# A change to a kernel

A Trainium2 kernel in raw Bass. Each change is traced through the code before it is run; then its result is given, and at the end why.

## The inputs

From the reference program:

~~~python
kernel_name = 'mk_gnn_ffn_d1_gnn_r8_a1a64c'
~~~

The reference program's inputs, by name, type and shape:

~~~text
x: float32 [12500, 256]
src: int32 [212500]
dst: int32 [212500]
edge_attr_32: float32 [212500, 32]
L0_gnn_W_down: float32 [64, 256]
L0_gnn_b_down: float32 [64]
L0_gnn_W_time: float32 [64, 32]
L0_gnn_b_time: float32 [64]
L0_gnn_W_fusion: float32 [64, 128]
L0_gnn_b_fusion: float32 [64]
L0_gnn_W_up: float32 [256, 64]
L0_gnn_b_up: float32 [256]
L0_ffn_sW1: float32 [256, 256]
L0_ffn_sb1: float32 [256]
L0_ffn_sW2: float32 [256, 128]
L0_ffn_sb2: float32 [128]
L0_ffn_sW3: float32 [128, 256]
L0_ffn_sb3: float32 [256]
L0_ffn_eW1: float32 [4, 256, 128]
L0_ffn_eb1: float32 [4, 128]
L0_ffn_eW2: float32 [4, 128, 64]
L0_ffn_eb2: float32 [4, 64]
L0_ffn_eW3: float32 [4, 64, 256]
L0_ffn_eb3: float32 [4, 256]
L0_ffn_gW: float32 [256, 4]
L0_ffn_gb: float32 [4]
~~~

## The kernel

This version passes the check below. Parts that the changes do not touch are left out, as marked.

~~~python
from contextlib import ExitStack
import concourse.bass as bass
import numpy as np
from concourse import mybir
P = 128
TILES_A_GROUP = 2
GROUPS_A_STEP = 4
GROUPS_A_SET = 104
SETS = 8
BLOCK = 3
NODES_A_BUCKET = 256
def weight_columns(d, a, ed, sh1, sh2, e, h1, h2, out):
    k = d // P
    return {
        "wd": (P, (k, a)), "wt": (3 * ed + 1, (3 * a,)), "wf_node": (2 * a, (2 * a,)), "wf_time": (a, (a,)), "wu": (a + 1, (d,)),
        "w1": (P, (k, sh1)), "we1": (P, (e, k, h1)), "w2": (P, (k, sh2)), "w3": (P, (out,)), "we2": (P, (e, h2)),
        "we3": (P, (e // 2, out)), "b3": (9 * (e + 1), (out,)), "b3_part": (9 * (e + 1), (3,)), "spread": (9 * (e + 1), (e // 2, P)), "wg": (P, (k, e)), "bg": (P, (e,)),
        "b_d": (2 * a, (1,)), "b_f": (2 * a, (1,)), "b_1": (P, (k,)), "b_2": (P, (1,)), "b_e1": (P, (e,)), "b_e2": (P, (e // 2,)),
    }
def gnn_ffn(nc, x, src_e, src_g, attr, weights, dims, out):
    f32r, f16, u16 = mybir.dt.float32r, mybir.dt.float16, mybir.dt.uint16
    f32, bf16, i32 = mybir.dt.float32, mybir.dt.bfloat16, mybir.dt.int32
    ALU, ACT, AX = mybir.AluOpType, mybir.ActivationFunctionType, mybir.AxisListType
    N, D = x.shape
    D, A, ED, SH1, SH2, E_, H1, H2, OUT = dims
    NT = -(-N // P)
    ET = src_e.shape[1]
    GT, GS, GP = TILES_A_GROUP, GROUPS_A_STEP, GROUPS_A_SET
    G = GT * P
    NGR = ET // GT
    TS = GT * GS
    NS = ET // TS
    SPS = GP // GS
    assert NGR == SETS * GP and NS == SETS * SPS
    HB = NODES_A_BUCKET // P
    NB = -(-NT // HB)
    SH = NODES_A_BUCKET.bit_length() - 1
    RG = (G + NB * (BLOCK - 1)) // BLOCK
    assert RG <= P and NB + 2 <= P
    SETS_OF_PART = (2, 3, 3)
    SETS_OF_SORT = (1, 2, 2, 2, 1)
    NPARTS, NSORTS = len(SETS_OF_PART), len(SETS_OF_SORT)
    set_cuts = [sum(SETS_OF_PART[:k]) for k in range(NPARTS + 1)]
    sort_cuts = [sum(SETS_OF_SORT[:k]) for k in range(NSORTS + 1)]
    parts = [(set_cuts[k] * SPS, set_cuts[k + 1] * SPS) for k in range(NPARTS)]
    part_of = [k for k, (s0, s1) in enumerate(parts) for _ in range(s0, s1)]
    ng = [(s1 - s0) * GS for s0, s1 in parts]
    CH, CL, CR = 128, 3, 1
    CSH = CH.bit_length() - 1
    loads = [-(-(n * RG // CH + NB) // CL) for n in ng]
    n_ch = [n * CL for n in loads]
    assert CL == 3 and max(n_ch) + CL < 500
    offs_at = [sum(n_ch[:k]) for k in range(NPARTS)]
    ONE, MID, LOW, LO, PW = A, A + 2, 2 * A + 2, 3 * A + 2, 3 * A + 4
    ROW = BLOCK * PW
    SW = A + 1
    BW = HB * SW
    Z = 16
    ENDS = CH // Z
    NSMALL = Z.bit_length() - 1
    NZ = NSMALL + ENDS
    ZERO_ROWS = 64
    assert NB + CL - 1 <= ZERO_ROWS
    ONES_AT = 3 * ED
    TN = 4
    NG = -(-NT // TN)
    K = D // P
    assert (A, D, H1, H2, E_, SH1, SH2, OUT) == (64, 256, 128, 64, 4, 256, 128, 256)
    EPS = 1e-5
    BIG = float(1 << 17)
    nt = [min(TN, NT - TN * g) for g in range(NG)]
    rows = [[min(P, N - (TN * g + t) * P) for t in range(nt[g])] for g in range(NG)]
    tables = [nc.dram_tensor(f"table{k}", (n * CH, ROW), bf16, kind="Internal").ap() for k, n in enumerate(n_ch)]
    fused_dram = nc.dram_tensor("fused_node", (NG * A, TN * P), f32, kind="Internal").ap()
    x_ln = nc.dram_tensor("x_ln", (NG * P, TN * D), f32, kind="Internal").ap()
    with ExitStack() as ctx:
        def sb(name, shape, dt):
            return ctx.enter_context(nc.sbuf_tensor(name, shape, dt))
        def sem(name):
            return ctx.enter_context(nc.semaphore(name))
        NATTR, NPAY, NROWS, NTB, NSLOT, NXA, NIB = 3, 3, 7, 4, 3, 3, 4
        s_w, s_src, s_src_g, s_src_rest, s_zero_ends = sem("s_w"), sem("s_src"), sem("s_src_g"), sem("s_src_rest"), sem("s_zero_ends")
        s_attr = [sem(f"s_attr{i}") for i in range(NATTR)]
        s_scatter = [sem(f"s_scatter{i}") for i in range(NROWS)]
        s_fused_out = [sem(f"s_fused_out{i}") for i in range(2)]
        s_fused_in = [sem(f"s_fused_in{i}") for i in range(2)]
        s_table = [sem(f"s_table{i}") for i in range(NTB)]
        s_x = [sem(f"s_x_in{i}") for i in range(NXA)]
        s_xln = [sem(f"s_xln{i}") for i in range(2)]
        s_xln_in = [sem(f"s_xln_in{i}") for i in range(2)]
        s_out = [sem(f"s_out{i}") for i in range(2)]
        s_iota, s_zeros, s_const, s_narrow, s_attr_one, s_units = sem("s_iota"), sem("s_zeros"), sem("s_const"), sem("s_narrow"), sem("s_attr_one"), sem("s_units")
        s_hi, s_lo_all, s_keys, s_one = sem("s_hi"), sem("s_lo_all"), sem("s_keys"), sem("s_one")
        s_in_bucket, s_bucket_ps, s_size, s_size_ps = sem("s_in_bucket"), sem("s_bucket_ps"), sem("s_size"), sem("s_size_ps")
        s_sort, s_code_ps, s_codes = sem("s_sort"), sem("s_code_ps"), sem("s_codes")
        s_z, s_high, s_less_high, s_mid, s_less_mid, s_low, s_lo = (sem(f"s_{n}") for n in ("z", "high", "less_high", "mid", "less_mid", "low", "lo"))
        s_slot, s_begun, s_dest_ps, s_dest, s_moved, s_rows = (sem(f"s_{n}") for n in ("slot", "begun", "dest_ps", "dest", "moved", "rows"))
        s_b3, s_w1 = sem("s_b3"), sem("s_w1")
        s_hot, s_sum_ps, s_added = sem("s_hot"), sem("s_sum_ps"), sem("s_added")
        s_stat_a, s_mv_a, s_sd_a, s_rs_a = sem("s_stat_a"), sem("s_mv_a"), sem("s_sd_a"), sem("s_rs_a")
        s_xn_a, s_xs_a, s_xt_ps, s_xt_a = sem("s_xn_a"), sem("s_xs_a"), sem("s_xt_ps"), sem("s_xt_a")
        s_down, s_nf_a, s_fuse_a, s_fused_a = sem("s_down"), sem("s_nf_a"), sem("s_fuse_a"), sem("s_fused_a")
        s_minus_half, s_w5_zero, s_w5_one, s_fused_one = sem("s_minus_half"), sem("s_w5_zero"), sem("s_w5_one"), sem("s_fused_one")
        s_mean, s_ntf_ps, s_ntf_t, s_fuse_ps = sem("s_mean"), sem("s_ntf_ps"), sem("s_ntf_t"), sem("s_fuse_ps")
        s_pre, s_fused, s_up, s_x1 = sem("s_pre"), sem("s_fused"), sem("s_up"), sem("s_x1")
        s_stat, s_mv, s_var_eps, s_rs, s_xn = sem("s_stat"), sem("s_mv"), sem("s_var_eps"), sem("s_rs"), sem("s_xn")
        s_y_ps, s_yt, s_yt_top, s_yt_high, s_yt_low = sem("s_y_ps"), sem("s_yt"), sem("s_yt_top"), sem("s_yt_high"), sem("s_yt_low")
        s_gate_ps, s_logits, s_gm, s_ge, s_top = sem("s_gate_ps"), sem("s_logits"), sem("s_gm"), sem("s_ge"), sem("s_top")
        s_exp_gap, s_weigh, s_w5, s_w5_ps, s_w5_t = sem("s_exp_gap"), sem("s_weigh"), sem("s_w5"), sem("s_w5_ps"), sem("s_w5_t")
        s_hid_ps, s_hid, s_spread, s_mul = sem("s_hid_ps"), sem("s_hid"), sem("s_spread"), sem("s_mul")
# ... lines 111 to 132 left out
        HIGH_BITS = -(1 << 12)
        we3 = views["we3"]
        b3, b3_part = views["b3"], views["b3_part"]
        S = 9 * (E_ + 1)
# ... lines 137 to 143 left out
        below = sb("below", [P, P], f32)
        step_back = sb("step_back", [P, P], f32)
        minus_ident = sb("minus_ident", [P, P], bf16)
        ones_bf = sb("ones_bf", [P, P], bf16)
        pick_bucket = sb("pick_bucket", [P, 2 * P - 1], bf16)
        eps_col = sb("eps_col", [P, 1], f32)
        real_col = sb("real_col", [P, 1], f32)
        big_col = sb("big_col", [P, 1], f32)
        end_col = sb("end_col", [P, 1], f32)
        zeroed_col = sb("zeroed_col", [P, 1], f32)
        first_rank = sb("first_rank", [P, E_], f32)
        SUMS = (NB + 1) * BW
        sums_all = sb("sums", [P, max(SUMS, Z * ROW // 2)], f32)
        sums = sums_all[:, 0:SUMS]
        offs = sb("offs", [1, sum(n_ch)], i32)
        load_rows = sb("load_rows", [1, sum(loads)], i32)
        tot_i = sb("tot_i", [1, 1], i32)
        last_load = sb("last_load", [1, 1], f32)
        ARENA = 32640
        arena = sb("arena", [P, ARENA], f32)
        top = [0]
        def carve(shape, dt, partitions=P):
            free = int(np.prod(shape))
            words = free if dt in (f32, i32) else (free + 1) // 2
            a = arena[0:partitions, top[0]:top[0] + words]
            top[0] += words
            assert top[0] <= ARENA, top[0]
            if dt != f32:
                a = a.bitcast(dt)[:, 0:free]
            if len(shape) == 1:
                return a
            names = "abcd"[:len(shape)]
            return a.rearrange(f"p ({' '.join(names)}) -> p {' '.join(names)}",
                               **dict(zip(names[1:], shape[1:])))
        hi = carve([ET], bf16)
        lo = carve([ET], bf16)
        codes = carve([NGR, GT, 2], f16)
        keys = carve([G, SETS], u16, GP)
        idx_key = carve([G], f32, GP)
        NGM, NCM = max(ng), max(n_ch)
        cnt_i = carve([NGM], i32)
        n_blocks = carve([NGM], f32)
        blocks_to = carve([NGM], f32)
        zeros_row = carve([NGM], f32)
        place = cnt_i.bitcast(f32)
        begin = [carve([n, 2], f16) for n in ng]
        hop = [carve([n, 2], bf16) for n in ng]
        col_i = carve([2], i32)
        col_f = carve([6], f32)
        iota_end = carve([ENDS], f32)
        ceil_add = carve([NSMALL + 1], i32)
        ceil_shift = carve([NSMALL + 1], i32)
        unit_scale = carve([NSMALL + 1], f32)
# ... lines 197 to 201 left out
        zero_v = carve([ENDS], f32)
        zero_idx = [carve([NSMALL + ENDS], i32) for _ in range(NPARTS)]
        iota_chunk = carve([max(NCM, BLOCK * P)], f32)
        started = carve([NCM], bf16)
        SM = max(SETS_OF_SORT)
# ... lines 207 to 212 left out
        TC = CL * CR * BLOCK
# ... lines 214 to 218 left out
        iota_lo = carve([NODES_A_BUCKET], bf16)
        shared_from = top[0]
        tab = [carve([CL, CR, ROW], bf16) for _ in range(NTB)]
        hot = [carve([TC, NODES_A_BUCKET], bf16), w_all[:, w1_at:w1_at + TC * NODES_A_BUCKET // 2].bitcast(bf16).rearrange("p (t c) -> p t c", c=NODES_A_BUCKET)]
        loop_from = top[0]
        top[0] = shared_from
        W1_PIECES = 8
        b3_high = carve([OUT], bf16, S)
# ... lines 227 to 229 left out
        w1_top = carve([(w1_end - w1_at) // W1_PIECES], f32)
        top[0] = shared_from
        src_i = carve([ET], i32)
        src_j = carve([ET], i32)
        in_bucket = [carve([NGM, GT], bf16) for _ in range(NIB)]
        assert top[0] <= loop_from
        idx_i = carve([G], i32, GP)
        srcg_i = carve([SETS, G], i32, GP)
        used_0 = top[0]
        top[0] = loop_from
        xa = [carve([D], f32) for _ in range(NXA)]
        xn_a = carve([D], f32)
        xs_a = carve([D], f32)
        xt_a = [carve([K, P], f32) for _ in range(2)]
        nf_a = carve([P], f32)
        fused_a = [carve([P], f32) for _ in range(2)]
        stat_a = carve([6], f32)
        mv_a = [carve([2], f32) for _ in range(2)]
        sd_a = carve([1], f32)
        rs_a = [carve([1], f32) for _ in range(2)]
        rs_one = [carve([1], f32) for _ in range(2)]
        shift_a = [carve([1], f32) for _ in range(2)]
        used_1 = top[0]
        top[0] = 0
        cnt = carve([TN], f32)
        rcnt = carve([TN], f32)
        ntf = carve([TN, A], f32)
        ntf_t = carve([TN * P], f32, A)
        fused_in = [carve([TN * P], f32, A) for _ in range(2)]
        pre = carve([TN * P], f32, A)
        fused = carve([TN * P], f32, A + 1)
        xs = [carve([TN, D], f32) for _ in range(2)]
        x1 = [carve([TN, D], f32) for _ in range(2)]
        xn = carve([TN, D], f32)
        stat = carve([TN, 6], f32)
        mv = carve([TN, 2], f32)
        var_eps = carve([TN], f32)
        minus_half = carve([TN], f32)
        rs = carve([TN], f32)
        yt = carve([K, TN * P], f32)
        yt_top = carve([K, TN * P], f32)
        h1 = carve([K, TN * P], f32)
# ... lines 272 to 275 left out
        lg = carve([TN, E_], f32)
        gm = carve([TN], f32)
        ge = carve([TN, E_], f32)
        sel1 = carve([TN, E_], f32)
        sel2 = carve([TN, E_], f32)
        sc = carve([TN, E_], f32)
        m1 = carve([TN], f32)
        m2 = carve([TN], f32)
        mt = carve([TN], f32)
        wa = carve([TN], f32)
        wb = carve([TN], f32)
        w4 = carve([TN, E_], f32)
        w4_high = carve([TN, E_], bf16)
        w4_rest = carve([TN, E_], f32)
        w4_mid = carve([TN, E_], bf16)
        w5 = carve([TN, 3, 3, E_ + 1], f32)
        w5_t = carve([TN * P], bf16, S)
        o = [carve([TN, D], f32) for _ in range(2)]
        assert max(used_0, used_1, top[0]) <= ARENA, (used_0, used_1, top[0])
        moved = ctx.enter_context(nc.psum_tensor("moved", [P, 4 * 512], f32))
        bank = [moved[:, 512 * i:512 * (i + 1)] for i in range(4)] + [ctx.enter_context(nc.psum_tensor(f"bank{i}", [P, 512], f32)) for i in range(4, 8)]
        def b3d(a, n, m):
            return a.unsqueeze(2).to_broadcast([a.shape[0], n, m])
        def b3r(a, n, m):
            return a.unsqueeze(1).to_broadcast([a.shape[0], n, m])
        def pairs(a, n):
            return a.rearrange("p (c u) -> p c u", u=2).unsqueeze(1).to_broadcast([P, n, a.shape[1] // 2, 2])
        def each_pair(a, n):
            return a.unsqueeze(2).to_broadcast([P, a.shape[1], n // 2, 2])
        def in_pairs(a):
            return a.rearrange("p t (c u) -> p t c u", u=2)
        zsrc = sums_all[:].bitcast(bf16)
        idx_f = iota_chunk[0:GP, 0:G]
        SIZE = {name: i + 1 for i, name in enumerate((
            "cnt", "halved", "n_blocks", "blocks_to", "rows_i", "chunks_i", "rows_f", "chunks", "first", "row0", "begin", "place", "placed", "started", "hop_f", "hop0", "hop1",
            "raised", "units_i", "odd", "units_f", "units", "unplaced", "zero_idx_small", "end", "zero_f", "zero_v", "zero_idx", "offs", "total", "half", "half_f", "load_rows"))}
        SIZE_PS = {name: i + 1 for i, name in enumerate(("begin", "hop", "offs"))}
        def size_no(k, name):
            return k * len(SIZE) + SIZE[name]
        def size_ps_no(k, name):
            return k * len(SIZE_PS) + SIZE_PS[name]
        STAGES = []
        for k in range(1, G.bit_length()):
            STAGES.append((1 << (k - 1), True))
            STAGES += [(1 << d, False) for d in range(k - 2, -1, -1)]
        NST = len(STAGES)
        MIDDLE = ("split", "runs", "blocks", "places")
        SORT_STEPS = 2 * NST + len(MIDDLE) + 1
        def middle_ops(b):
            n = SETS_OF_SORT[b]
            return (2, 3 + n, 4, 4 + n)
        def sort_ops(b):
            return 4 * NST + sum(middle_ops(b)) + 1
        def sort_no(b):
            return sum(sort_ops(q) for q in range(b))
        sort_windows = [None, (1, 20), (29, 72), (81, 124), (133, 174)]
        assert all(w is None or w[1] % 2 == 0 and w[1] + 2 * SETS_OF_SORT[b] < sort_cuts[b] * SPS for b, w in enumerate(sort_windows))
        sort_at, code_at = {}, {}
        for b in range(1, NSORTS):
# ... lines 335 to 340 left out
        def code_no(b, q):
            return sort_cuts[b] + q + 1
        node_at = {}
        NODE_STEPS = {"load": 0, "stats": 1, "root": 2, "inverse": 3, "normed": 4, "keep_x": 5, "transposes": 5, "evacuate": 5, "down": 6, "down_relu": 6, "fuse": 7, "keep": 7, "store": 8}
        PAIRED = ("down", "down_relu", "fuse", "keep", "store")
        assert NT % 2 == 0 and TN % 2 == 0 and 2 * A == P
        for a in range(NT):
            for name, k in NODE_STEPS.items():
                if name in PAIRED and a % 2 == 0:
                    continue
                node_at.setdefault(1 + 2 * a + k, []).append((a, name))
        bucket_at, sizes_at, ends_at = {}, {}, {}
        SIZE_CUTS = (0, 8, 13, 25, 29)
        size_steps = SIZE_CUTS[-1]
        at = 2
        for k in range(1, NPARTS):
            for b in range(NB):
                bucket_at.setdefault(at + b // 4, []).append((k, b))
            at += -(-NB // 4) + 1
            for i in range(len(SIZE_CUTS) - 1):
                sizes_at[at] = (k, i)
                at += 1
        assert at < parts[0][1]
        for k in range(NPARTS):
            first = 2 if k == 0 else max(q for q in sizes_at if sizes_at[q][0] == k) + 1
            last = min([q for q in sizes_at if sizes_at[q][0] == k + 1] + [parts[0][1] + 2])
            for r in range(NZ):
                ends_at.setdefault(first + r * (last - first) // NZ, []).append((k, r))
        b3_at = 4
        w1_pieces_at = {6 + 2 * c: c for c in range(W1_PIECES)}
        sum_first = [sum(loads[:k]) for k in range(NPARTS)]
        N_LOADS = sum(loads)
        LAST = NPARTS - 1
        turn_at = {}
        for k in range(LAST):
            start, stop = parts[k + 1][0] + 4, parts[k + 1][1] + 1
            n_turns = loads[k] + 2
            for i in range(n_turns):
                turn_at.setdefault(start + i * (stop - start) // n_turns, []).append((k, i - 1))
        last_turns = [(LAST, n) for n in range(-1, loads[LAST] + 1)]
        n_steps = max(NS + 2, max(node_at) + 1)
        ZB, SB, MB = 4, (5, 6), 7
        moved8 = moved[:].rearrange("p (s c) -> p s c", c=256)
        z = bank[ZB][:, :].rearrange("p (t a) -> p t a", a=A)
        dest_ps = bank[MB][:, 400:400 + GS]
        def part_of_pay(s, c0, n):
            return pay[s % NPAY][:, :, c0:c0 + n]
        def upper(s, c0, n):
            return pay[s % NPAY].bitcast(bf16)[:, :, 2 * c0 + 1:2 * (c0 + n):2]
        def scattered(n):
            return 16 * (n // NROWS + 1)
        def sum_bank(t, c):
            return bank[SB[t % 2]][:, c * BW:(c + 1) * BW]
        def bucket_tiles(k):
            return hi[:, parts[k][0] * TS:parts[k][1] * TS]
        BX, BO, BH, BS, BG = (0, 1), (2, 3), (4, 5), 6, 7
        U = {name: i for i, name in enumerate(("h1_0", "h1_1", "e1_0", "e1_1", "h2", "e1_2", "e2_0", "e1_3", "e2_1"))}
        TOP, WEIGH = 15, 9
        def hid_no(g, name):
            return 9 * g + U[name] + 1
        def half(i, t):
            return bank[i[t // 2]][:, (t % 2) * D:(t % 2 + 1) * D]
        def full_tiles(g):
            return sum(r == P for r in rows[g])
        def landed(g, per_group):
            return sum(per_group(q) for q in range(g % 2, g + 1, 2)) * 16
        def x_dmas(g):
            return (full_tiles(g) > 0) + (full_tiles(g) < nt[g])
        def turn_loads(k, n):
            if n == -1:
                return range(min(NTB - 1, loads[k]))
            return range(n + NTB - 1, min(n + NTB, loads[k]))
        def sync_program(e):
            e.dma_start(src_i, src_e).then_inc(s_src, 16)
            e.dma_start(w_all[:], weights).then_inc(s_w, 16)
            def load_attr(n):
                if n >= NATTR:
                    e.wait_ge(s_z, n - NATTR + 1)
                e.dma_start(attr_in[n % NATTR][0:ONES_AT], attr[:, n, :, :]).then_inc(s_attr[n % NATTR], 16)
            row_reg = e.alloc_register("row")
            def load_table(k, n):
# ... lines 422 to 426 left out
                if n == 0:
                    for g in range(parts[k][1] * GS - NROWS, parts[k][1] * GS):
                        e.wait_ge(s_scatter[g % NROWS], scattered(g))
                    e.wait_ge(s_zero_ends, 16 * NZ * (k + 1))
                e.reg_load(row_reg, load_rows[0:1, t:t + 1])
                row = e.snap(row_reg, min_val=0, max_val=(loads[k] - 1) * CL * CH)
                e.dma_start(tab[t % NTB], tables[k][bass.ds(row, CL * CH), :].rearrange("(c p r) w -> p c r w", p=P, r=CR)).then_inc(s_table[t % NTB], 16)
            for n in range(NATTR):
                load_attr(n)
            for step in range(n_steps):
# ... lines 437 to 441 left out
                for a, name in node_at.get(step, []):
                    g, t = a // TN, a % TN
                    if name == "load":
                        if a >= NXA:
                            e.wait_ge(s_xs_a, a - NXA + 1)
                        else:
                            e.wait_ge(s_lo_all, 1)
                            e.wait_ge(s_keys, 4)
# ... lines 450 to 461 left out
            def load_xs(g):
                if g >= 2:
                    e.wait_ge(s_x1, landed_x1(g - 2))
                e.dma_start(xs[g % 2][:, 0:nt[g], :].rearrange("p t d -> p (t d)"), x_ln[g * P:(g + 1) * P, 0:nt[g] * D]).then_inc(s_xln_in[g % 2], 16)
                if g >= 2:
                    e.wait_ge(s_pre, g - 1)
                e.dma_start(fused_in[g % 2][:, 0:nt[g] * P], fused_dram[g * A:(g + 1) * A, 0:nt[g] * P]).then_inc(s_fused_in[g % 2], 16)
            def landed_x1(g):
                return 2 * (g + 1)
# ... lines 471 to 489 left out
        def tensor_program(e):
            def count_bucket(k, b):
                i = k * NB + b
                e.wait_ge(s_in_bucket, i + 1)
                if b == 0 and k:
                    e.wait_ge(s_size, size_no(k - 1, "load_rows"))
                for j in range(GT):
                    mm = e.matmul(bank[SB[0]][:, 0:ng[k]], pick_bucket[:, P - 1 - b:2 * P - 1 - b], in_bucket[i % NIB][:, 0:ng[k], j], start=b == 0 and j == 0, stop=b == NB - 1 and j == GT - 1)
                mm.then_inc(s_bucket_ps, 1)
            def sizes(k, phase):
# ... lines 500 to 507 left out
                if phase == 2:
                    e.wait_ge(s_size, size_no(k, "hop_f"))
                    e.wait_ge(s_size, size_no(k, "started"))
                    e.matmul(ps[0:1, 500:501], end_col[:], col_f[:, 2:3], start=True, stop=True)
                    e.matmul(ps[0:1, 0:n_ch[k]], ones_bf[0:NB + 1, 0:1], started[0:NB + 1, 0:n_ch[k]], start=True, stop=True).then_inc(s_size_ps, 1)
            def turn_codes(b, q):
                e.wait_ge(s_sort, sort_no(b + 1))
                n = SETS_OF_SORT[b]
                code = sort_t[0][:, 0:G * n].rearrange("p (i s) -> p i s", s=n)
                for j in range(GT):
                    mm = e.transpose(bank[MB][:, j * GP:(j + 1) * GP], code[:, j * P:(j + 1) * P, q], ident[0:GP, 0:GP])
                mm.then_inc(s_code_ps, 1)
            def features(s):
                e.wait_ge(s_attr[s % NATTR], 16 * (s // NATTR + 1))
                if s:
                    e.wait_ge(s_low, s)
                for q in range(3):
                    w = min(3, TS - 3 * q) * A
                    mm = e.matmul(bank[ZB][:, q * 3 * A:q * 3 * A + w], attr_in[s % NATTR][0:ONES_AT + 1, q, :], wt[:, 0:w], start=q == 0, stop=True, skip_group_check=True)
                mm.then_inc(s_z, 1)
# ... lines 528 to 540 left out
            def take_off(s, c0):
                return e.matmul(z, minus_ident[:], upper(s, c0, A), start=False, stop=True, skip_group_check=True)
            def find_rows(s):
                k = part_of[s]
                if s == parts[k][0]:
                    e.wait_ge(s_size, size_no(k, "hop1"))
                e.wait_ge(s_begun, s + 1)
                for a in range(GS):
                    for h in range(2):
                        mm = e.matmul(dest_ps[:, a:a + 1], begun[s % NSLOT][:, a, :], hop[k][:, GS * (s - parts[k][0]) + a, h:h + 1], start=h == 0, stop=h == 1)
                mm.then_inc(s_dest_ps, 1)
            def add_up(k, n, c):
# ... lines 553 to 565 left out
                mm.then_inc(s_sum_ps, 1)
            e.wait_ge(s_const, 1)
            for b in range(NB):
                count_bucket(0, b)
            for phase in range(3):
                sizes(0, phase)
            e.wait_ge(s_w, 16)
            e.wait_ge(s_attr_one, 1)
            features(0)
            e.wait_ge(s_one, NPAY)
# ... lines 576 to 651 left out
            def expert2(g, q):
                w = nt[g] * P
                u = hid_no(g, f"e2_{q}")
                e.wait_ge(s_hid, max(u - 2, hid_no(g, f"e1_{2 * q + 1}")))
                for i in range(2):
                    mm = e.matmul(bank[BH[(u - 1) % 2]][i * H2:(i + 1) * H2, 0:w], we2[:, 2 * q + i, :], e1[:, 2 * q + i, 0:w], start=True, stop=True)
                mm.then_inc(s_hid_ps, 1)
            def final(g, lhs, rhs, first, done):
                for t in range(nt[g]):
                    mm = e.matmul(half(BO, t), lhs[:, t * P:(t + 1) * P], rhs, start=first and t % 2 == 0, stop=done, skip_group_check=True)
                return mm
            e.wait_ge(s_fused_one, 1)
            for i in range(NG + 1):
# ... lines 665 to 731 left out
                if heavy:
                    e.wait_ge(s_mul, 2 * h + 2)
                    final(h, e2[:, 1, :], we3[:, 1, :], False, True).then_inc(s_out_ps, 1)
        def vector_program(e):
            def size_step(k, i):
                ps, n, m = bank[SB[0]], ng[k], n_ch[k]
                def sized(ins):
                    return ins.then_inc(s_size, 1)
                def after(name):
                    e.wait_ge(s_size, size_no(k, name))
                if i == 0:
                    e.wait_ge(s_bucket_ps, (k + 1) * NB)
                    sized(e.tensor_scalar(cnt_i[:, 0:n], ps[:, 0:n], float(BLOCK - 1), 171.0, ALU.add, ALU.mult))
                elif i == 1:
# ... lines 746 to 790 left out
                elif i == 16:
                    after("rows_i")
                    if k == 0:
                        e.wait_ge(s_units, 1)
                    sized(e.tensor_tensor(units_i, ceil_add, col_i[:, 0:1].to_broadcast([P, NSMALL + 1]), ALU.add))
                elif i == 17:
# ... lines 797 to 818 left out
                elif i == 24:
                    after("zero_v")
                    sized(e.scalar_tensor_tensor(zero_idx[k][:, NSMALL:NZ], zero_v, 8.0 * BIG, zero_f, ALU.mult, ALU.add))
                elif i == 25:
                    e.wait_ge(s_size_ps, size_ps_no(k, "offs"))
# ... lines 824 to 831 left out
                elif i == 28:
                    after("half_f")
                    sized(e.tensor_scalar(load_rows[0:1, sum_first[k]:sum_first[k] + loads[k]], iota_chunk[0:1, 0:loads[k]], last_load[:], float(CL * CH), ALU.min, ALU.mult))
            def count_bucket(k, b):
                i = k * NB + b
                if i >= NIB:
                    e.wait_ge(s_bucket_ps, i - NIB + 1)
                h = bucket_tiles(k)
                e.tensor_scalar(in_bucket[i % NIB][:, 0:ng[k], :].rearrange("p g j -> p (g j)"), h, float(b), None, ALU.is_equal).then_inc(s_in_bucket, 1)
            sorted_ops = [0]
            def op(ins):
                sorted_ops[0] += 1
                return ins.then_inc(s_sort, 1)
            def after_op():
                e.wait_ge(s_sort, sorted_ops[0])
            def exchange(stage, old, new, n):
# ... lines 848 to 858 left out
                after_op()
                op(e.tensor_tensor(small, a, b, ALU.min))
                op(e.tensor_tensor(large, a, b, ALU.max))
            def sort_step(b, i):
                n = SETS_OF_SORT[b]
                m = G * n
                def flat(t):
                    return t[:, 0:m]
                def v(t):
                    return t[:, 0:m].rearrange("p (i s) -> p i s", s=n)
# ... lines 869 to 873 left out
                if i < NST:
                    exchange(i, keys[:, :, sort_cuts[b]:sort_cuts[b + 1]] if i == 0 else v(u[(i - 1) % 2]), v(u[i % 2]), n)
                elif i == NST:
                    after_op()
# ... lines 878 to 880 left out
                elif i == NST + 1:
# ... lines 882 to 888 left out
                    for q in range(n):
                        op(e.tensor_tensor_scan(v(f[1])[:, :, q], v(t[1])[:, :, q], sort_zero, 0.0, ALU.max, ALU.add))
                elif i == NST + 2:
                    after_op()
# ... lines 893 to 910 left out
                elif i < SORT_STEPS - 1:
                    q = i - NST - 4
                    exchange(q, v(f[q % 2]), v(f[(q + 1) % 2]), n)
                else:
                    after_op()
                    op(e.tensor_tensor(v(t[0]), v(f[NST % 2]), b3d(idx_key, G, n), ALU.subtract))
                    assert sorted_ops[0] == sort_no(b + 1)
            regs = [e.alloc_register(f"column{i}") for i in range(CL)]
            PIECE = CR * BLOCK
            def begin_hot(k, n):
                t = sum_first[k] + n
                if t == 0:
                    e.wait_ge(s_const, 3)
                e.wait_ge(s_table[t % NTB], 16 * (t // NTB + 1))
                if t >= 2:
                    e.wait_ge(s_sum_ps, CL * (t - 1))
            def hot_piece(k, n, c):
                t = sum_first[k] + n
                lo_of = tab[t % NTB].rearrange("p c r (h w) -> p (c r h) w", h=BLOCK)[:, c * PIECE:(c + 1) * PIECE, LO:LO + 2]
                e.tensor_tensor(in_pairs(hot[t % 2][:, c * PIECE:(c + 1) * PIECE]), pairs(iota_lo, PIECE), each_pair(lo_of, NODES_A_BUCKET), ALU.is_equal).then_inc(s_hot, 1)
            def begin_add(k, n):
                t = sum_first[k] + n
                if n == 0:
                    e.wait_ge(s_size, size_no(k, "load_rows"))
                    e.wait_ge(s_zero_ends, 16 * NZ * NPARTS)
                e.reg_load(regs, offs[0:1, t * CL:(t + 1) * CL])
                columns = [e.snap(r, min_val=0, max_val=NB * BW) for r in regs]
                e.wait_ge(s_sum_ps, CL * (t + 1))
                return columns
            def add_chunk(k, n, c, column):
                t = sum_first[k] + n
                if CL * t + c:
                    e.wait_ge(s_added, CL * t + c)
                d = sums[:, bass.ds(column, BW)]
                e.tensor_tensor(d, d, sum_bank(t, c), ALU.add).then_inc(s_added, 1)
            def turn(k, n):
                adding, making = n >= 1, n + 1 < loads[k]
                if adding:
                    columns = begin_add(k, n - 1)
                for c in range(CL):
                    if adding:
                        add_chunk(k, n - 1, c, columns[c])
                    if making:
                        if c == 0:
                            begin_hot(k, n + 1)
                        hot_piece(k, n + 1, c)
            e.wait_ge(s_iota, 1)
            e.tensor_scalar(below[:], iota_row[:], iota_col[:, 0:1], None, ALU.is_gt)
            e.tensor_scalar(ident[:], iota_row[:], iota_col[:, 0:1], None, ALU.is_equal).then_inc(s_narrow, 1)
            e.tensor_scalar(step_back[:], iota_row[:], -1.0, iota_col[:, 0:1], ALU.add, ALU.is_equal).then_inc(s_narrow, 1)
            e.memset(ones_bf[:], 1.0)
            e.memset(eps_col[:], EPS)
            e.memset(zeros_row, 0.0)
            e.memset(pick_bucket[:], 0.0).then_inc(s_narrow, 1)
            e.tensor_scalar(real_col[:], iota_col[:], float(NB), None, ALU.is_lt)
            e.tensor_scalar(end_col[:], iota_col[:], float(NB), None, ALU.is_equal)
            e.tensor_scalar(zeroed_col[:], iota_col[:], float(NB + CL - 1), None, ALU.is_lt)
            e.tensor_scalar(big_col[:], iota_col[:], float(NB), BIG, ALU.is_equal, ALU.mult)
            e.tensor_scalar(idx_key, idx_f, 1024.0, 1.0, ALU.mult, ALU.add)
            e.tensor_copy(idx_i, idx_f).then_inc(s_narrow, 1)
            e.wait_ge(s_narrow, 3)
            e.memset(pick_bucket[:, P - 1:P], 1.0)
            e.tensor_scalar(minus_ident[:], ident[:], -1.0, None, ALU.mult)
            e.tensor_tensor(step_back[:], ident[:], step_back[:], ALU.subtract).then_inc(s_const, 1)
            e.tensor_copy(iota_16, iota_chunk[:, 0:BLOCK * P]).then_inc(s_const, 1)
            e.tensor_copy(iota_lo, iota_chunk[:, 0:NODES_A_BUCKET]).then_inc(s_const, 1)
            for q in attr_in:
                ins = e.memset(q[ONES_AT:ONES_AT + 1], 1.0)
            ins.then_inc(s_attr_one, 1)
            e.wait_ge(s_src_g, 16)
            e.wait_ge(s_narrow, 4)
            e.tensor_scalar(srcg_i[:, 0, :], srcg_i[:, 0, :], -NODES_A_BUCKET, None, ALU.bitwise_and).then_inc(s_keys, 1)
            e.wait_ge(s_src, 16)
# ... lines 984 to 986 left out
            e.wait_ge(s_hi, 1)
            e.tensor_copy(hi, src_j).then_inc(s_hi, 1)
            e.tensor_scalar(src_i, src_i, NODES_A_BUCKET - 1, None, ALU.bitwise_and).then_inc(s_hi, 1)
            e.wait_ge(s_keys, 2)
            e.wait_ge(s_hi, 2)
            for i in range(SORT_STEPS):
                sort_step(0, i)
                if i < NB:
                    count_bucket(0, i)
                if 1 <= i - NB <= size_steps:
                    size_step(0, i - NB - 1)
            for i in range(SORT_STEPS - NB - 1, size_steps):
                size_step(0, i)
            def one_hots(s):
                k = part_of[s]
                if s == parts[k][0]:
                    e.wait_ge(s_size, size_no(k, "begin"))
                if s >= NSLOT:
                    e.wait_ge(s_dest_ps, s - NSLOT + 1)
                begin4 = begin[k][:, GS * (s - parts[k][0]):GS * (s - parts[k][0] + 1), :]
                e.tensor_tensor(in_pairs(begun[s % NSLOT]), pairs(iota_16[:, 0:P], GS), each_pair(begin4, P), ALU.is_ge).then_inc(s_begun, 1)
                if s % SPS == 0:
                    e.wait_ge(s_codes, s // SPS + 1)
                if s == 0:
                    e.wait_ge(s_const, 2)
                if s >= NSLOT:
                    e.wait_ge(s_moved, GS * (s - NSLOT + 1))
                code8 = codes.rearrange("p g j u -> p (g j) u")[:, s * TS:(s + 1) * TS, :]
                e.tensor_tensor(in_pairs(slot_hot[s % NSLOT]), pairs(iota_16, TS), each_pair(code8, BLOCK * P), ALU.is_equal).then_inc(s_slot, 1)
            one_hots(0)
            for step in range(n_steps):
                s = step
                turns = turn_at.get(step, [])
                for k, n in turns[:1]:
                    turn(k, n)
                if s + 1 < NS:
                    one_hots(s + 1)
                if step == 0:
                    e.wait_ge(s_src_rest, 16)
                    e.tensor_scalar(srcg_i[:, 1:, :], srcg_i[:, 1:, :], -NODES_A_BUCKET, None, ALU.bitwise_and).then_inc(s_keys, 1)
                    e.wait_ge(s_keys, 3)
                    e.tensor_tensor(keys[:, :, 1:].rearrange("p g s -> p s g"), srcg_i[:, 1:, :], b3r(idx_i, SETS - 1, G), ALU.add).then_inc(s_keys, 1)
                    e.wait_ge(s_keys, 4)
                for k, n in turns[1:]:
                    turn(k, n)
                for a, name in node_at.get(step, []):
                    xg = xa[a % NXA]
                    if name == "stats":
                        e.wait_ge(s_x[a % NXA], 16 * (a // NXA + 1))
                        if a:
                            e.wait_ge(s_mv_a, a)
# ... lines 1038 to 1050 left out
                for b, i in sort_at.get(step, []):
                    sort_step(b, i)
                for k, b in bucket_at.get(step, []):
                    count_bucket(k, b)
                if step in sizes_at:
                    k, phase = sizes_at[step]
                    for i in range(SIZE_CUTS[phase], SIZE_CUTS[phase + 1]):
                        size_step(k, i)
# ... lines 1059 to 1085 left out
            def mean(g):
                n = nt[g]
                s3 = sums[:, g * TN * SW:(g * TN + n) * SW].rearrange("p (t c) -> p t c", c=SW)
                if g:
                    e.wait_ge(s_mean, 3 * g)
                e.tensor_scalar(cnt[:, 0:n], s3[:, :, ONE], 1.0, None, ALU.max).then_inc(s_mean, 1)
                e.wait_ge(s_mean, 3 * g + 1)
                e.reciprocal(rcnt[:, 0:n], cnt[:, 0:n]).then_inc(s_mean, 1)
                e.wait_ge(s_mean, 3 * g + 2)
                if g:
                    e.wait_ge(s_ntf_ps, g)
                e.tensor_tensor(ntf[:, 0:n, :], s3[:, :, 0:A], b3d(rcnt[:, 0:n], n, A), ALU.mult).then_inc(s_mean, 1)
# ... lines 1098 to 1104 left out
            for i in range(NG + 1):
# ... lines 1106 to 1114 left out
                if heavy:
# ... lines 1116 to 1137 left out
                    if h:
                        e.wait_ge(s_w5_ps, h)
                    else:
                        e.wait_ge(s_w5_one, 1)
                    for t in range(n):
# ... lines 1143 to 1202 left out
                if light:
# ... lines 1204 to 1211 left out
                    e.wait_ge(s_logits, g + 1)
                    e.tensor_reduce(gm[:, 0:n], sc[:, 0:n, :], AX.X, ALU.max).then_inc(s_gm, 1)
                    e.wait_ge(s_gm, 2 * g + 1)
                    e.tensor_tensor(lg[:, 0:n, :], sc[:, 0:n, :], b3d(gm[:, 0:n], n, E_), ALU.subtract).then_inc(s_gm, 1)
# ... lines 1216 to 1223 left out
                    for m, sel in ((m1, sel1), (m2, sel2)):
                        e.tensor_reduce(m[:, 0:n], v(ge), AX.X, ALU.max).then_inc(s_top, 1)
                        e.wait_ge(s_top, z + 1)
                        e.tensor_tensor(v(sc), v(ge), c(m), ALU.is_equal).then_inc(s_top, 1)
                        e.wait_ge(s_top, z + 2)
                        e.tensor_tensor(v(sc), v(sc), b3r(first_rank[:], n, E_), ALU.mult).then_inc(s_top, 1)
                        e.wait_ge(s_top, z + 3)
                        e.tensor_reduce(mt[:, 0:n], v(sc), AX.X, ALU.max).then_inc(s_top, 1)
                        e.wait_ge(s_top, z + 4)
                        e.tensor_tensor(v(sel), v(sc), c(mt), ALU.is_equal).then_inc(s_top, 1)
# ... lines 1234 to 1250 left out
        def scalar_program(e):
            def relu_z(s, c0):
                return e.activation(part_of_pay(s, c0, A), z, ACT.Relu)
            def keep_rows(n):
                e.wait_ge(s_moved, n + 1)
                if n >= NROWS:
                    e.wait_ge(s_scatter[n % NROWS], scattered(n - NROWS))
                e.activation(row_buf[n % NROWS], moved8[:, 4 * (n % 2):4 * (n % 2) + 3, 0:PW], ACT.Copy).then_inc(s_rows, 1)
            def keep_codes(b, q):
                q += sort_cuts[b]
                e.wait_ge(s_code_ps, q + 1)
                for j in range(GT):
                    ins = e.activation(codes[:, q * GP:(q + 1) * GP, j, :], b3d(bank[MB][:, j * GP:(j + 1) * GP], GP, 2), ACT.Copy)
                ins.then_inc(s_codes, 1)
            def keep_dest(s):
                e.wait_ge(s_dest_ps, s + 1)
                if s >= 3:
                    for n in range(GS * (s - 3), GS * (s - 2)):
                        e.wait_ge(s_scatter[n % NROWS], scattered(n))
                e.activation(dest[s % 3], dest_ps, ACT.Identity, bias=iota_col[:, 0:1]).then_inc(s_dest, 1)
            def relu_high(s):
                e.wait_ge(s_z, s + 1)
                if s >= NPAY:
                    e.wait_ge(s_moved, GS * (s - NPAY + 1))
                relu_z(s, 0).then_inc(s_high, 1)
                e.activation(pay[s % NPAY][:, :, LO:LO + 2], b3d(lo[:, s * TS:(s + 1) * TS], TS, 2), ACT.Copy).then_inc(s_lo, 1)
            e.dma_start(srcg_i[:, 0:1, :], src_g[:, 0:1, :]).then_inc(s_src_g, 16)
            e.dma_start(srcg_i[:, 1:, :], src_g[:, 1:, :]).then_inc(s_src_rest, 16)
            e.wait_ge(s_iota, 1)
            e.activation(sums_all[:], iota_col[:, 0:1].to_broadcast(list(sums_all.shape)), ACT.Copy, scale=0.0).then_inc(s_zeros, 1)
            e.wait_ge(s_hi, 3)
            e.activation(lo, src_i, ACT.Copy).then_inc(s_lo_all, 1)
# ... lines 1283 to 1339 left out
            def relu(g, name, out_sb, bias):
                u = hid_no(g, name)
                e.wait_ge(s_hid_ps, u)
                e.activation(out_sb[:, 0:nt[g] * P], bank[BH[(u - 1) % 2]][:, 0:nt[g] * P], ACT.Relu, bias=bias).then_inc(s_hid, 1)
# ... lines 1344 to 1399 left out
        def gpsimd_program(e):
# ... lines 1401 to 1403 left out
            e.iota(iota_end, pattern=[[1, ENDS]], base=0, channel_multiplier=0, allow_small_or_imprecise_dtypes=True)
            e.iota(iota_chunk, pattern=[[1, iota_chunk.shape[1]]], base=0, channel_multiplier=0, allow_small_or_imprecise_dtypes=True).then_inc(s_iota, 1)
            e.iota(ceil_shift, pattern=[[1, NSMALL + 1]], base=0, channel_multiplier=0)
            for r in range(NSMALL + 1):
                e.memset(ceil_add[:, r:r + 1], (1 << r) - 1)
                ins = e.memset(unit_scale[:, r:r + 1], float(CH >> r))
            ins.then_inc(s_units, 1)
            for i, q in enumerate(pay):
                if i:
                    e.wait_ge(s_one, i)
                e.memset(q[:, :, ONE:ONE + 1], 1.0)
                e.memset(q[:, :, ONE + 1:ONE + 2], 0.0).then_inc(s_one, 1)
            def zero_ends(k, r):
                unit = 1 << min(r, NSMALL)
                zrows = tables[k].rearrange("(n r) c -> n (r c)", r=unit)
                if r == 0:
                    if k == 0:
                        e.wait_ge(s_zeros, 1)
                    e.wait_ge(s_size, size_no(k, "zero_idx"))
                e.indirect_dma_start(out=zrows, out_offset=bass.IndirectOffsetOnAxis(ap=zero_idx[k][0:ZERO_ROWS, r:r + 1], axis=0),
                                     in_=zsrc[0:ZERO_ROWS, 0:unit * ROW], in_offset=None, bounds_check=n_ch[k] * CH // unit - 1, oob_is_err=False).then_inc(s_zero_ends, 16)
            for step in range(n_steps):
                if 0 <= step - 1 < NS:
                    s = step - 1
                    k = part_of[s]
                    e.wait_ge(s_dest, s + 1)
                    for a in range(GS):
                        n = GS * s + a
                        e.wait_ge(s_rows, n + 1)
                        e.indirect_dma_start(out=tables[k], out_offset=bass.IndirectOffsetOnAxis(ap=dest[s % 3][:, a:a + 1], axis=0),
                                             in_=row_buf[n % NROWS].rearrange("p h w -> p (h w)"), in_offset=None, bounds_check=n_ch[k] * CH - 1, oob_is_err=False).then_inc(s_scatter[n % NROWS], 16)
                for k, r in ends_at.get(step, []):
                    zero_ends(k, r)
            e.wait_ge(s_minus_half, 1)
            for g in range(NG):
                n = nt[g]
                e.wait_ge(s_var_eps, g + 1)
                if g:
                    e.wait_ge(s_xn, g)
# ... lines 1443 to 1445 left out
            def _(e):
                sync_program(e)
            @block.tensor
            def _(e):
                tensor_program(e)
            @block.vector
            def _(e):
                vector_program(e)
            @block.scalar
            def _(e):
                scalar_program(e)
            @block.gpsimd
            def _(e):
                gpsimd_program(e)
def kernel(**inputs):
# ... lines 1461 to 1467 left out
    total = SETS * GROUPS_A_SET * group
    assert n < node_tiles * P and edges <= total
    src = np.full((total,), node_tiles * P - 1, np.int32)
    src[:edges] = a["src"]
# ... lines 1472 to 1477 left out
    def by_partition(w):
        return w.reshape(-1, P, w.shape[-1]).transpose(1, 0, 2)
# ... lines 1480 to 1494 left out
    parts = {
# ... lines 1496 to 1500 left out
        "we3": ew3.reshape(e // 2, 2 * h2, -1).transpose(1, 0, 2), "b3": np.tile(np.vstack([a[f + "eb3"], a[f + "sb3"][None]]), (9, 1)), "b3_part": b3_part, "spread": spread,
        "wg": by_partition(a[f + "gW"]), "bg": np.broadcast_to(a[f + "gb"], (P, e)),
        "b_d": np.tile(a[g + "b_down"], 2)[:, None], "b_f": np.tile(a[g + "b_fusion"], 2)[:, None],
# ... lines 1504 to 1510 left out
    for name, (used, shape) in columns.items():
        free = int(np.prod(shape))
        weights[:used, at:at + free] = parts[name].reshape(used, free)
        at += free
    given = [("x", a["x"]), ("src_e", src.reshape(-1, P).T), ("src_g", src.reshape(SETS, GROUPS_A_SET, group).transpose(1, 0, 2)), ("attr", attr), ("weights", weights)]
    nc = bacc.Bacc("TRN2", target_bir_lowering=False, num_devices=1)
    arrays, args = {}, []
    for name, v in given:
        v = np.ascontiguousarray(v)
        arrays[f"in_{name}"] = v
        args.append(nc.dram_tensor(f"in_{name}", v.shape, mybir.dt.from_np(v.dtype), kind="ExternalInput").ap())
    args.append(nc.dram_tensor("out_rows", (n, d), mybir.dt.float32, kind="ExternalOutput").ap())
# ... lines 1523 to 1525 left out
~~~

## The check

Each version is built for the chip and then run in the instruction-level simulator with its race detector on. The run must end, and the outputs must be finite and agree with the reference within bounds. A version can fail by a data race, a semaphore race, a deadlock, NaN or inf, wrong values, a read of memory that it has not written, or a refusal by the build. The simulator fills memory that was never written with NaN and refuses most reads of bytes that still belong to an earlier tile.

## Change 1, to the kernel above

~~~diff
--- before.py
+++ after.py
@@ -89,7 +89,7 @@
         s_xln = [sem(f"s_xln{i}") for i in range(2)]
         s_xln_in = [sem(f"s_xln_in{i}") for i in range(2)]
         s_out = [sem(f"s_out{i}") for i in range(2)]
-        s_iota, s_zeros, s_const, s_narrow, s_attr_one, s_units = sem("s_iota"), sem("s_zeros"), sem("s_const"), sem("s_narrow"), sem("s_attr_one"), sem("s_units")
+        s_iota, s_zeros, s_zeros_late, s_const, s_narrow, s_attr_one, s_units = sem("s_iota"), sem("s_zeros"), sem("s_zeros_late"), sem("s_const"), sem("s_narrow"), sem("s_attr_one"), sem("s_units")
         s_hi, s_lo_all, s_keys, s_one = sem("s_hi"), sem("s_lo_all"), sem("s_keys"), sem("s_one")
         s_in_bucket, s_bucket_ps, s_size, s_size_ps = sem("s_in_bucket"), sem("s_bucket_ps"), sem("s_size"), sem("s_size_ps")
         s_sort, s_code_ps, s_codes = sem("s_sort"), sem("s_code_ps"), sem("s_codes")
@@ -159,7 +159,7 @@
         load_rows = sb("load_rows", [1, sum(loads)], i32)
         tot_i = sb("tot_i", [1, 1], i32)
         last_load = sb("last_load", [1, 1], f32)
-        ARENA = 32640
+        ARENA = 35136
         arena = sb("arena", [P, ARENA], f32)
         top = [0]
         def carve(shape, dt, partitions=P):
@@ -175,7 +175,6 @@
             names = "abcd"[:len(shape)]
             return a.rearrange(f"p ({' '.join(names)}) -> p {' '.join(names)}",
                                **dict(zip(names[1:], shape[1:])))
-        hi = carve([ET], bf16)
         lo = carve([ET], bf16)
         codes = carve([NGR, GT, 2], f16)
         keys = carve([G, SETS], u16, GP)
@@ -250,6 +249,12 @@
         rs_one = [carve([1], f32) for _ in range(2)]
         shift_a = [carve([1], f32) for _ in range(2)]
         used_1 = top[0]
+        top[0] = max(used_0, used_1)
+        late_from = top[0]
+        hi = carve([ET], bf16)
+        top[0] = late_from
+        zsrc_late = carve([Z * ROW], bf16, ZERO_ROWS)
+        used_2 = top[0]
         top[0] = 0
         cnt = carve([TN], f32)
         rcnt = carve([TN], f32)
@@ -291,7 +296,7 @@
         w5 = carve([TN, 3, 3, E_ + 1], f32)
         w5_t = carve([TN * P], bf16, S)
         o = [carve([TN, D], f32) for _ in range(2)]
-        assert max(used_0, used_1, top[0]) <= ARENA, (used_0, used_1, top[0])
+        assert max(used_2, top[0]) <= ARENA, (used_2, top[0])
         moved = ctx.enter_context(nc.psum_tensor("moved", [P, 4 * 512], f32))
         bank = [moved[:, 512 * i:512 * (i + 1)] for i in range(4)] + [ctx.enter_context(nc.psum_tensor(f"bank{i}", [P, 512], f32)) for i in range(4, 8)]
         def b3d(a, n, m):
@@ -361,9 +366,11 @@
                 sizes_at[at] = (k, i)
                 at += 1
         assert at < parts[0][1]
+        LATE_PIECES = 4
+        late_zeros_at = {max(bucket_at) + 1 + 2 * q: q for q in range(LATE_PIECES)}
         for k in range(NPARTS):
-            first = 2 if k == 0 else max(q for q in sizes_at if sizes_at[q][0] == k) + 1
-            last = min([q for q in sizes_at if sizes_at[q][0] == k + 1] + [parts[0][1] + 2])
+            first = 2 if k == 0 else parts[k][0] + 2
+            last = min(sizes_at) if k == 0 else parts[k][1] - 2
             for r in range(NZ):
                 ends_at.setdefault(first + r * (last - first) // NZ, []).append((k, r))
         b3_at = 4
@@ -932,7 +939,7 @@
                 t = sum_first[k] + n
                 if n == 0:
                     e.wait_ge(s_size, size_no(k, "load_rows"))
-                    e.wait_ge(s_zero_ends, 16 * NZ * NPARTS)
+                    e.wait_ge(s_zero_ends, 16 * NZ)
                 e.reg_load(regs, offs[0:1, t * CL:(t + 1) * CL])
                 columns = [e.snap(r, min_val=0, max_val=NB * BW) for r in regs]
                 e.wait_ge(s_sum_ps, CL * (t + 1))
@@ -1016,6 +1023,9 @@
             one_hots(0)
             for step in range(n_steps):
                 s = step
+                if step in late_zeros_at:
+                    q, piece = late_zeros_at[step], Z * ROW // LATE_PIECES
+                    e.memset(zsrc_late[:, q * piece:(q + 1) * piece].bitcast(f32), 0.0).then_inc(s_zeros_late, 1)
                 turns = turn_at.get(step, [])
                 for k, n in turns[:1]:
                     turn(k, n)
@@ -1419,9 +1429,11 @@
                 if r == 0:
                     if k == 0:
                         e.wait_ge(s_zeros, 1)
+                    else:
+                        e.wait_ge(s_zeros_late, LATE_PIECES)
                     e.wait_ge(s_size, size_no(k, "zero_idx"))
                 e.indirect_dma_start(out=zrows, out_offset=bass.IndirectOffsetOnAxis(ap=zero_idx[k][0:ZERO_ROWS, r:r + 1], axis=0),
-                                     in_=zsrc[0:ZERO_ROWS, 0:unit * ROW], in_offset=None, bounds_check=n_ch[k] * CH // unit - 1, oob_is_err=False).then_inc(s_zero_ends, 16)
+                                     in_=(zsrc if k == 0 else zsrc_late)[0:ZERO_ROWS, 0:unit * ROW], in_offset=None, bounds_check=n_ch[k] * CH // unit - 1, oob_is_err=False).then_inc(s_zero_ends, 16)
             for step in range(n_steps):
                 if 0 <= step - 1 < NS:
                     s = step - 1
~~~

### Trace

1. The hunks, in order.
 - Semaphore line: a new `s_zeros_late`.
 - `ARENA` goes from 32640 to 35136 words per partition.
 - `hi = carve([ET], bf16)` leaves the front of the arena.
 - After `used_1`: `late_from = max(used_0, used_1)`; `hi` and `zsrc_late` (`[Z * ROW]` bf16 on `ZERO_ROWS` partitions) are both carved from it.
 - The assert uses `used_2`.
 - `late_zeros_at` is new; `ends_at` gets new `first` and `last` for k = 1, 2.
 - `begin_add` waits `16 * NZ` instead of `16 * NZ * NPARTS`.
 - The vector loop gains a memset of `zsrc_late` with `s_zeros_late`.
 - `zero_ends` waits for it and takes its source from it for k > 0.

2. Sizes. ROW = 3·(3·64+4) = 588, Z·ROW = 9408 bf16 = 4704 words. ET = 8·104·2 = 1664 bf16 = 832 words. NGR = 832, SPS = 26, so `parts` = (0,52), (52,130), (130,208). NZ = 4+8 = 12.

3. Does the arena still fit? Losing 832 words and adding 4704 puts `used_2` 3872 words above the old maximum of `used_0` and `used_1`; the assert needs that old maximum to be at most 31264. Several carves (lines 197 to 201, 207 to 218) are left out, so the sum cannot be formed. The printed sizes allow it: from `shared_from`, `used_0` is 1664+1664+1248+256+2048 = 6880 words and `used_1` is 4680+2193 = 6873. The whole-SBUF growth is 2496·4 = 9984 bytes; the total also cannot be formed. No printed line shows an overflow.

4. Is the late region shared with anything besides `hi`? Both early layouts end at or below `late_from`. The later layout starts at `top[0] = 0`; its large printed carves (`xs`, `x1`, `o` at 2048 words each, the others 1024 or less) do not come near the late region, even allowing several thousand words for lines 272 to 275. So the only alias is `hi` with words 0 to 831 of `zsrc_late`, on partitions 0 to 63.

5. Who reads `hi`, and until when? `bucket_tiles(k)` reads it in the vector engine's `count_bucket`. Part 0 is counted before the step loop, and parts 1 and 2 at the steps in `bucket_at`. Writing M for `max(bucket_at)`, the memsets fall at M+1, M+3, M+5, M+7. A piece is 9408/4 = 2352 bf16 = 1176 words, so piece 0 alone covers all 832 words of `hi` on partitions 0 to 63. It is issued on VectorE after the last `count_bucket`. No read of `hi` follows in the program.

6. Is that write after read ordered without a wait? The final `tensor_scalar` of `count_bucket` at step M may be directly followed by the memset, apart from whatever lines 1059 to 1085 hold. Both are VectorE instructions. The Trainium skill's PSUM page says the VectorE queue is strict FIFO, and its VectorE page warns that the per-op drain does not make a same-engine read after write safe: a reader may see stale bytes of an earlier writer. Here the order is the opposite: the reader goes first and the writer streams behind it through the same pipe, so the earlier instruction has fetched an element before the later one's write lands. The values are safe. Does the detector demand an explicit wait here? The code itself guards one apparent case, `e.wait_ge(s_mv_a, a)` ahead of `stats`, so this stays a residual risk, not a demonstrated fault.

7. Is the memset operand legal? It covers 64 partitions, starts at multiples of 1176 words, and the slice of 2352 bf16 bitcasts to 1176 f32. The memset is in SBUF on VectorE. Zero bits are zero in bf16 too. The pieces cover 4·2352 = 9408 elements exactly.

8. Are all bytes written before the DMA reads them? `zero_ends` with r == 0 and k = 1 runs `e.wait_ge(s_zeros_late, LATE_PIECES)`, and the four memsets are the only increments. Four is reached only when all are complete. The widest DMA is `unit * ROW` = 16·588 = 9408 columns on 64 rows, exactly the buffer. k = 2 comes later on the same issuing queue, and waits again.

9. Can those waits close a cycle? Sizes follow the last bucket block at M+2 to M+5, leaving `at` = M+6, and `assert at < parts[0][1]` gives M+6 < 52. So the last memset, at M+7, is at step 52 at the latest. `zero_ends(1, 0)` comes at gpsimd step 54. The vector memsets wait for nothing themselves, and the vector's path to step 52 needs only scatters of earlier steps, issued before gpsimd reaches 54. No cycle.

10. The new issue times. k = 0 keeps first = 2 and `min(sizes_at)`, which is the first phase of k = 1, the same value as before. k = 1: first = 54, last = 128; r = 0 at 54, r = 6 at 54+37 = 91, r = 11 at 54+67 = 121. k = 2: first = 132, last = 206; r = 11 at 199. `n_steps` is at least 210, so all 36 DMAs are issued.

11. Do zero fills now collide with scatters of their own part? Scatters of part 1 are issued at gpsimd steps 53 to 130, around the fills. Part 0 already has this interleaving, and both target rows that `size_step` computes: fills go to the rows left after each bucket's end, scatters to the placed rows. The index lines are partly left out; the formulas do not depend on time, and the same ones serve each k, so disjoint rows for part 0 mean disjoint rows here.

12. Are the table loads still behind their fills? `load_table` with n == 0 waits `16 * NZ * (k + 1)`: 192, 384, 576. Turns for k = 1 begin at step 134, after the fills of k = 1 are issued by 121; k = 2 loads come in `last_turns`. Both counts are reachable.

13. The weakened wait. The old value 576 protected `sums`, since every fill read `zsrc`, which is `sums_all`. Now k > 0 reads `zsrc_late`, so only the first 12 DMAs read the bytes `add_chunk` overwrites. Waiting 192 matches. Could k = 1 DMAs contribute to 192 before a k = 0 DMA lands? They are issued from step 54, while part 0's are issued before `min(sizes_at)`. The DMA page warns that increments from DMAs in flight together may fill a count. The same kind of threshold on this counter is used by sync's `16 * NZ * (k + 1)` with later fills outstanding: formerly the k = 1 and k = 2 fills were issued by step 54, before the k = 0 turn at 56, so that exposure existed already and is now smaller. In addition the first add waits `s_sum_ps`, behind a table load that itself waits for 192.

14. Forecast. No certain fault was found. The riskiest new access is memset piece 0 over `hi`, closed by VectorE program order after the last `count_bucket`; the reads of `zsrc_late` are closed by `e.wait_ge(s_zeros_late, LATE_PIECES)`. Remaining doubts are a detector strict on same-engine write after read, the partial count at 192, and the space sum. The version is expected to pass.

Verdict before the run: it passes the check (chance of passing: 75 in 100).

### Result

The version failed with a data race.

~~~text
RaceCondition: Single-core race (core 0)
WRITE(arena) without proper synchronization with prior op READ(arena) which is DVE instruction #756, but this WRITE is only synchronized with DVE instructions through #753.
Prior Instruction I-37996 : DVE TensorScalarPtr wait:S[s_bucket_ps]>=143 out=[dt.bfloat16@arena_set+54952:[[70272, 128], [1, 624]]] in=[dt.bfloat16@arena_set+61848:[[70272, 128], [1, 624]], 48] op0=AluOpType.is_equal reverse0=False op1=AluOpType.bypass reverse1=False apply_transpose=False is_tensor_scalar_addr=False is_scalar_tensor_tensor=False is_tensor_tensor_scan=False negate_second_output=False  update:S[s_in_bucket]++1
Current Instruction I-37997 : DVE Memset out=[dt.float32@arena_set+30404:[[35136, 64], [1, 1176]]] mode=Const constant=0  update:S[s_zeros_late]++1
~~~

## Trying a fix

Step 6 left this as a risk: I-37996, DVE #756, is `count_bucket(2, 48)` (i = 146, wait 143) reading `hi`; I-37997 is memset piece 0, synchronized through #753. The new alias needs its completion: `s_in_bucket` at NPARTS·NB = 147, waited for beside the memset. Other pieces miss `hi`.

~~~diff
--- before.py
+++ after.py
@@ -1026,4 +1026,5 @@
                 if step in late_zeros_at:
                     q, piece = late_zeros_at[step], Z * ROW // LATE_PIECES
+                    e.wait_ge(s_in_bucket, NPARTS * NB)
                     e.memset(zsrc_late[:, q * piece:(q + 1) * piece].bitcast(f32), 0.0).then_inc(s_zeros_late, 1)
                 turns = turn_at.get(step, [])
~~~

Every `count_bucket` increments `s_in_bucket` once, and all 147 precede `late_zeros_at` in VectorE order, so the wait is reachable, covers every read of `hi`, and has no uncounted increment. It adds no space and cannot deadlock. The remaining risk is a fault hidden behind this one: the lowered `16 * NZ` wait with later fills outstanding, or the fills of parts 1 and 2 issued among their scatters. Part 0 already did both, which favours a pass. Chance of passing: 83 in 100.

The patched version passed the check.

The pass confirms that completion of the last count read is what the memset lacked. The patch cures the fault and keeps the whole change; the patched version was not run on a chip. It gives up only a possible overlap of that read with piece 0. The wait stands before all four pieces, but pieces 1 to 3 find it already met, so it adds no order there. No other printed place needs mending. That no left-out line reads `hi` after the counts, and that the fills and the scatters of one part go to separate rows, rests on the passing run, since lines are left out there.

## Why change 1 failed

The rule is the detector's: queue position on DVE does not synchronize a write with an earlier read of the same bytes; a wait on the read's own increment does. Before the change `hi` had its own words throughout the step loop, so no memset followed its reads there. For the chip it is unclear: the Trainium skill's VectorE page measures stale reads after writes without a wait, which is the opposite order.

The trace in hindsight. Step 6 found the pair and closed it too early: "the earlier instruction has fetched an element before the later one's write lands. The values are safe." Strict FIFO issue was taken as proof for overlapping bytes, and the detector's demand was left as "a residual risk". Step 14 rests on the same ground with "closed by VectorE program order".

The printed code showed the discipline: `mean` runs `e.wait_ge(s_mean, 3 * g)` before overwriting `cnt`, which an earlier DVE op read. The memset had no such wait, though the increment it needed, `s_in_bucket`, was already there. In the passing kernel, the front words that `hi` held are reused by the layout carved from `top[0] = 0`, where `mean` writes `cnt` only after the step loop.

Step 3's open arena sum is settled by the memset's address: 30404 + 4704 = 35108, at most 35136. Its open SBUF total is settled by the build, since both versions reached the simulator. Steps 8 and 12 recount as written, and the partial-count doubt of step 13 drew no report from the patched version.

To carry over. When a change aliases a new buffer onto one that the same engine still reads, look for a wait that covers the completion of the last read, on its own increment or on one ordered after it, before the first write over those bytes; VectorE queue order alone does not satisfy this race detector.
